# A change to a kernel

A Trainium2 kernel in Tile for eight cores. Each change is traced through the code before it is run; then its result is given, and at the end why.

## The inputs

From the reference program:

~~~python
kernel_name = 'mk_decoder_postln_d1_seqx_r8_7f679b'
~~~

The reference program's inputs, by name, type and shape, before any split over the cores:

~~~text
x: bfloat16 [16, 64, 256]
ctx_2048: bfloat16 [16, 64, 256]
L0_attn_Wq: bfloat16 [256, 256]
L0_attn_Wk: bfloat16 [256, 256]
L0_attn_Wv: bfloat16 [256, 256]
L0_attn_Wo: bfloat16 [256, 256]
L0_xattn_Wq: bfloat16 [64, 64]
L0_xattn_bq: bfloat16 [64]
L0_xattn_Wk: bfloat16 [64, 64]
L0_xattn_bk: bfloat16 [64]
L0_xattn_Wv: bfloat16 [64, 64]
L0_xattn_bv: bfloat16 [64]
L0_xattn_Wo: bfloat16 [64, 64]
L0_xattn_bo: bfloat16 [64]
L0_ffn_rms_weight: bfloat16 [256]
L0_ffn_router_w: bfloat16 [256, 8]
L0_ffn_w_gate: bfloat16 [8, 256, 128]
L0_ffn_w_up: bfloat16 [8, 256, 128]
L0_ffn_w_down: bfloat16 [8, 128, 256]
L0_ffn_sw_gate: bfloat16 [256, 128]
L0_ffn_sw_up: bfloat16 [256, 128]
L0_ffn_sw_down: bfloat16 [128, 256]
~~~

## The kernel

This version passes the check below.

~~~python
import numpy as np
import ml_dtypes
from concourse import mybir
from concourse.libnrt import ArmIdentity
from concourse.replica_groups import get_cc_xor_peer_info
BF = mybir.dt.bfloat16
F32 = mybir.dt.float32
ALU = mybir.AluOpType
ACTF = mybir.ActivationFunctionType
ALL = ("core_a", "core_b", "hbm")
def input_shard_spec():
    return {
        "x": (ALL, None, None),
        "ctx_2048": (ALL, None, None),
    }
def _tables():
    p = np.arange(128)
    rot = np.zeros((128, 128), np.float32)
    for o in range(128):
        g, c = o // 8, o % 8
        if c < 4:
            rot[o, g * 8 + c + 4] = -1.0
        else:
            rot[o, g * 8 + c - 4] = 1.0
    par = ((p[:, None] // 16) % 2 == np.arange(2)[None, :]).astype(np.float32)
    m16 = (p[:, None] // 8 == np.arange(16)[None, :]).astype(np.float32)
    half = (p[:, None] // 64 == np.arange(2)[None, :]).astype(np.float32)
    masks = np.concatenate([par, half, m16], axis=1).astype(np.float32)
    c1 = np.concatenate([np.eye(128, dtype=np.float32), rot.T], axis=1).astype(ml_dtypes.bfloat16)
    inv = 1.0 / 10000.0 ** (np.arange(0, 8, 2, dtype=np.float32) / np.float32(8))
    f = np.arange(256, dtype=np.float32)[None, :] * inv[p % 4].astype(np.float32)[:, None]
    cs = np.stack([np.cos(f).reshape(128, 2, 128), np.sin(f).reshape(128, 2, 128)], axis=2)
    return masks, c1, cs.reshape(128, 512).astype(ml_dtypes.bfloat16)
def kernel(tc, ins, outs):
    nc = tc.nc
    out = outs[0]
    V, S, G, T, SP = nc.vector, nc.scalar, nc.gpsimd, nc.tensor, nc.sync
    tm, t1, t2 = _tables()
    mdram = nc.inline_tensor(tm, name="masktab")
    c1dram = nc.inline_tensor(t1, name="rottab")
    csdram = nc.inline_tensor(t2, name="cstab")
    with (
        tc.sbuf_pool(name="w", bufs=1) as wp,
        tc.sbuf_pool(name="pt", bufs=3) as ptp,
        tc.psum_pool(name="pa", bufs=2) as pa,
        tc.psum_pool(name="pz", bufs=1) as pz,
        tc.psum_pool(name="pb", bufs=3) as pb,
    ):
        tiles = {}
        def sb(shape, dt, name):
            if name not in tiles:
                tiles[name] = wp.tile(shape, dt, name=name)
            return tiles[name]
        def ps(shape, dt=F32):
            return pb.tile(shape, dt, name="ps")
        xb = sb([128, 256], BF, "xb")
        wq = sb([128, 2, 256], BF, "wq")
        wk = sb([128, 2, 256], BF, "wk")
        wv = sb([128, 2, 256], BF, "wv")
        wo = sb([128, 2, 256], BF, "wo")
        masks = sb([128, 20], F32, "masks")
        c1 = sb([128, 256], BF, "c1")
        cs = sb([128, 512], BF, "cs")
        ctx = sb([128, 256], BF, "ctx")
        wdup = sb([128, 4, 64], BF, "wdup")
        rows = sb([4, 128], BF, "rows")
        brow = sb([1, 2, 2, 128], BF, "brow")
        rwb = sb([128, 2, 8], BF, "rwb")
        wg = sb([128, 2, 9, 128], BF, "wg")
        wu = sb([128, 2, 9, 128], BF, "wu")
        wd = sb([128, 9, 256], BF, "wd")
        ident = sb([128, 128], BF, "ident")
        warm = sb([128, 512], BF, "warm")
        vaug = sb([128, 16, 17], BF, "vaug")
        vxa = sb([128, 2, 16, 9], BF, "vxa")
        ident32 = sb([128, 128], F32, "ident32")
        rw32 = sb([128, 2, 8], F32, "rw32")
        eps5 = sb([128, 1], F32, "eps5")
        ones1 = sb([128, 1], BF, "ones1")
        rec_all = sb([128, 48], F32, "rec_all")
        nhalf = sb([128, 2], F32, "nhalf")
        rT = c1[:, 128:256]
        par, half, m16 = masks[:, 0:2], masks[:, 2:4], masks[:, 4:20]
        def wsrc(k):
            return ins["L0_attn_W" + k][:, :].rearrange("(a p) i -> p a i", p=128)
        mine = sb([128, 256], BF, "mine")
        with tc.manual_schedule():
            V.memset(warm[:], 0.0)
            SP.dma_start(out=wq[:], in_=wsrc("q"))
            S.dma_start(out=xb[:], in_=ins["x"][:, :, :].rearrange("b s d -> (b s) d"))
            SP.dma_start(out=wk[:], in_=wsrc("k"))
            S.preload_act_table_set("natural_log_exp_and_others")
            SP.dma_start(out=wv[:], in_=wsrc("v"))
            SP.dma_start(out=masks[:], in_=mdram[:, :])
            def wdup_dma(j, k):
                SP.dma_start(
                    out=wdup[:, j, :], in_=ins["L0_xattn_W" + k][:, :].unsqueeze(0).to_broadcast([2, 64, 64])
                )
            wdup_dma(0, "k")
            SP.dma_start(out=c1[:], in_=c1dram[:, :])
            SP.dma_start(out=ctx[:], in_=ins["ctx_2048"][:, :, :].rearrange("b s d -> (b s) d"))
            SP.dma_start(out=wo[:], in_=wsrc("o"))
            SP.dma_start(out=cs[:], in_=csdram[:, :])
            wdup_dma(2, "q")
            wdup_dma(1, "v")
            wdup_dma(3, "o")
            G.memset(ident[:], 1.0)
            G.affine_select(
                out=ident[:],
                in_=ident[:],
                compare_op=ALU.is_equal,
                fill=0.0,
                base=0,
                pattern=[[-1, 128]],
                channel_multiplier=1,
            )
            for dst, k in (
                (brow[0:1, 0, 0, :], "k"),
                (brow[0:1, 1, 0, :], "q"),
                (rows[0:1, :], "v"),
                (rows[1:2, :], "o"),
            ):
                G.dma_start(
                    out=dst.rearrange("p (b o) -> p b o", b=2),
                    in_=ins["L0_xattn_b" + k][:].unsqueeze(0).unsqueeze(0).to_broadcast([1, 2, 64]),
                )
            G.dma_start(out=rows[2:4, :], in_=ins["L0_ffn_rms_weight"][:].rearrange("(k d) -> k d", k=2))
            wbd = sb([128, 4, 128], BF, "wbd")
            def blockdiag(w0, w1):
                for b in range(2):
                    G.tensor_scalar(
                        out=wbd[:, w0:w1, b * 64 : b * 64 + 64],
                        in0=wdup[:, w0:w1, :],
                        scalar1=half[:, b : b + 1],
                        scalar2=1.0,
                        op0=ALU.mult,
                        op1=ALU.mult,
                    )
            G.memset(ones1[:], 1.0)
            blockdiag(0, 1)
            brv = brow[:].rearrange("p j r (g a c) -> p j r g a c", a=2, c=4)
            for a, sign in ((0, -1.0), (1, 1.0)):
                G.tensor_scalar(
                    out=brv[:, :, 1, :, a, :],
                    in0=brv[:, :, 0, :, 1 - a, :],
                    scalar1=sign,
                    scalar2=1.0,
                    op0=ALU.mult,
                    op1=ALU.mult,
                )
            G.memset(eps5[:], 1e-5)
            G.memset(vxa[:, :, :, 8:9], 1.0)
            G.memset(nhalf[:], -0.5)
            blockdiag(1, 4)
            SP.dma_start(out=rwb[:], in_=ins["L0_ffn_router_w"][:, :].rearrange("(k p) e -> p k e", p=128))
            for t, k in ((wg, "gate"), (wu, "up")):
                if k == "up":
                    SP.dma_start(out=wd[:, 0:8, :], in_=ins["L0_ffn_w_down"][:, :, :].rearrange("e p f -> p e f"))
                    SP.dma_start(out=wd[:, 8, :], in_=ins["L0_ffn_sw_down"][:, :])
                for dk in range(2):
                    SP.dma_start(
                        out=t[:, dk, 0:8, :],
                        in_=ins["L0_ffn_w_" + k][:, dk * 128 : (dk + 1) * 128, :].rearrange("e p f -> p e f"),
                    )
                SP.dma_start(
                    out=t[:, :, 8, :], in_=ins["L0_ffn_sw_" + k][:, :].rearrange("(k p) f -> p k f", p=128)
                )
            wrm = pa.tile([128, 2, 512], F32, name="st")
            for i, n in enumerate((512, 512, 512, 512, 128)):
                T.matmul(wrm[:, i % 2, 0:n], lhsT=warm[:, 0:128], rhs=warm[:, 0:n], start=True, stop=True)
            V.memset(vaug[:, :, 16:17], 1.0)
            xT = sb([128, 2, 128], BF, "xT")
            def wtrans(w, outs):
                for ik in range(2):
                    for a in range(2):
                        T.transpose(
                            outs[ik][:, a * 128 : (a + 1) * 128], w[:, a, ik * 128 : (ik + 1) * 128], ident[:]
                        )
            def proj(wt, i, p):
                for ik in range(2):
                    T.matmul(
                        p,
                        lhsT=wt[ik][:, i * 128 : (i + 1) * 128],
                        rhs=xT[:, ik, :],
                        start=ik == 0,
                        stop=ik == 1,
                    )
            wqT = sb([128, 2, 256], BF, "wqT")
            wkT = [sb([128, 256], BF, f"wkT{ik}") for ik in range(2)]
            wvT = sb([128, 2, 256], BF, "wvT")
            woT = sb([128, 2, 256], BF, "woT")
            qm = sb([128, 2, 2, 128], BF, "qm")
            kT = sb([128, 2, 128], BF, "kT")
            p = ps([128, 2, 256], BF)
            wtrans(wq, [p[:, 0], p[:, 1]])
            V.tensor_copy(
                out=wqT[:].rearrange("p k (i a c) -> p k i a c", i=2, a=2),
                in_=p[:].rearrange("p k (a i c) -> p k i a c", a=2, i=2),
            )
            p = ps([128, 2, 128], BF)
            for ik in range(2):
                T.transpose(p[:, ik, :], xb[:, ik * 128 : (ik + 1) * 128], ident[:])
            S.copy(out=xT[:], in_=p[:])
            pk = [ps([128, 256], BF), pa.tile([128, 256], BF, name="st")]
            wtrans(wk, pk)
            for ik, copy in ((0, V.tensor_copy), (1, S.copy)):
                copy(
                    out=wkT[ik][:].rearrange("p (i a c) -> p i a c", i=2, a=2),
                    in_=pk[ik][:].rearrange("p (a i c) -> p i a c", a=2, i=2),
                )
            q0, q1 = ps([128, 128]), ps([128, 128])
            wqTs = [wqT[:, 0], wqT[:, 1]]
            proj(wqTs, 0, q0[:])
            proj(wqTs, 1, q1[:])
            p2 = ps([128, 2, 128])
            for i in range(2):
                proj(wkT, i, p2[:, i, :])
            for pr in range(2):
                V.tensor_scalar(
                    out=qm[:, pr, 0, :], in0=q0[:], scalar1=par[:, pr : pr + 1], scalar2=None, op0=ALU.mult
                )
                S.mul(out=qm[:, pr, 1, :], in_=q1[:], mul=par[:, pr : pr + 1])
            pwv = pz.tile([128, 2, 256], BF, name="z")
            wtrans(wv, [pwv[:, 0], pwv[:, 1]])
            S.copy(out=kT[:], in_=p2[:])
            V.tensor_copy(out=wvT[:], in_=pwv[:])
            wxk = sb([128, 2, 128], BF, "wxk")
            wx2 = sb([128, 4, 128], BF, "wx2")
            cols = sb([128, 4], F32, "cols")
            colsb = sb([128, 4], BF, "colsb")
            wxp = ps([128, 256])
            T.matmul(wxp[:], lhsT=wbd[:, 0, :], rhs=c1[:], start=True, stop=True)
            kr = ps([128, 2, 256])
            def krope_bias(r):
                T.matmul(
                    kr[:, r, :],
                    lhsT=brow[0:1, 0, r, :],
                    rhs=ones1[0:1, :].to_broadcast([1, 256]),
                    start=r == 0,
                    stop=False,
                )
            krope_bias(0)
            S.copy(out=wxk[:].rearrange("p r o -> p (r o)"), in_=wxp[:])
            pts = sb([128, 2, 2, 4, 64], BF, "pts")
            sts = []
            for a in range(2):
                st = pa.tile([128, 2, 512], F32, name="st")
                for i in range(2):
                    for b in range(2):
                        for jj in range(2):
                            r = 32 * (2 * a + jj)
                            T.matmul(
                                st[b * 64 : b * 64 + 64, jj, i * 128 : i * 128 + 128],
                                lhsT=kT[r : r + 32, i, b * 64 : b * 64 + 64],
                                rhs=qm[r : r + 32, :, i, b * 64 : b * 64 + 64],
                                start=True,
                                stop=True,
                            )
                sts.append(st)
            for a, sl in ((0, slice(0, 2)), (1, slice(0, 1)), (1, slice(1, 2))):
                S.activation(
                    out=pts[:, a, sl, :, :].rearrange("p j h q -> p j (h q)"),
                    in_=sts[a][:, sl, 0:256],
                    func=ACTF.Exp,
                    scale=0.25,
                )
            p = ps([128, 256])
            for ik in range(2):
                T.matmul(p[:], lhsT=xT[:, ik, :], rhs=wvT[:, ik, :], start=ik == 0, stop=ik == 1)
            for a in range(2):
                sl = slice(8 * a, 8 * a + 8)
                V.tensor_copy(out=vaug[:, sl, 0:16], in_=p[:].rearrange("p (h d) -> p h d", h=16)[:, sl, :])
            krope_bias(1)
            wop = pz.tile([128, 2, 256], BF, name="z")
            wtrans(wo, [wop[:, 0], wop[:, 1]])
            V.tensor_copy(out=woT[:], in_=wop[:])
            pc = ps([128, 4])
            T.matmul(pc[:], lhsT=rows[:], rhs=ident[0:4, 0:4], start=True, stop=True)
            S.copy(out=colsb[:], in_=pc[:])
            S.copy(out=cols[:], in_=pc[:])
            S.preload_act_table_set("abs_reciprocal_sqrt_and_small")
            kr2 = sb([128, 2, 256], F32, "kr2")
            kx = sb([128, 256], BF, "kx")
            kmask = sb([128, 16, 256], BF, "kmask")
            R = {}
            def z1_init():
                R["z1"] = pz.tile([128, 256], F32, name="z")
                T.matmul(R["z1"][:], lhsT=ident[:], rhs=xb[:], start=True, stop=False)
            rec_s = rec_all[:, 0:16]
            on = sb([128, 16, 16], BF, "on")
            oT = sb([128, 2, 128], BF, "oT")
            def self_av():
                R["o"] = o = pa.tile([128, 16, 17], F32, name="st")
                for a in range(2):
                    for h in (0, 1, 4, 5, 2, 3, 6, 7):
                        for b in range(2):
                            sl = slice(b * 64, b * 64 + 64)
                            T.matmul(
                                o[sl, 8 * a + h, :],
                                lhsT=pts[sl, a, (h // 2) % 2, (h // 4) * 2 + h % 2, :],
                                rhs=vaug[sl, 8 * a + h, :],
                                start=True,
                                stop=True,
                            )
                V.reciprocal(out=rec_s, in_=o[:, :, 16])
            def self_norm(a):
                sl = slice(8 * a, 8 * a + 8)
                V.tensor_tensor(
                    out=on[:, sl, :],
                    in0=R["o"][:, sl, 0:16],
                    in1=rec_s[:, sl].unsqueeze(2).to_broadcast([128, 8, 16]),
                    op=ALU.mult,
                )
            def self_trans():
                R["pt"] = [pa.tile([128, 128], BF, name="st") for _ in range(2)]
                for a in range(2):
                    T.transpose(
                        R["pt"][a][:], on[:, 8 * a : 8 * a + 8, :].rearrange("p h d -> p (h d)"), ident[:]
                    )
            def self_out():
                S.copy(out=oT[:, 0, :], in_=R["pt"][0][:])
                S.copy(out=oT[:, 1, :], in_=R["pt"][1][:])
                for a in range(2):
                    T.matmul(R["z1"][:], lhsT=oT[:, a, :], rhs=woT[:, a, :], start=False, stop=a == 1)
            self_av()
            z1_init()
            for r in range(2):
                T.matmul(kr[:, r, :], lhsT=wxk[:, r, :], rhs=ctx[:], start=False, stop=r == 1)
            for _ in range(3):
                T.matmul(R["z1"][:], lhsT=warm[:, 0:128], rhs=warm[:, 0:256], start=False, stop=False)
            self_norm(0)
            self_norm(1)
            V.tensor_tensor(
                out=kr2[:].rearrange("p r (a t) -> p a r t", a=2),
                in0=kr[:].rearrange("p r (a t) -> p a r t", a=2),
                in1=cs[:].rearrange("p (a r t) -> p a r t", a=2, r=2),
                op=ALU.mult,
            )
            self_trans()
            wxp = pa.tile([128, 2, 512], F32, name="st")
            T.matmul(wxp[:, 0, 0:256], lhsT=wbd[:, 2, :], rhs=c1[:], start=True, stop=True)
            for a, w in enumerate((1, 3)):
                T.matmul(wxp[:, 0, 256 + a * 128 : 384 + a * 128], lhsT=wbd[:, w, :], rhs=ident[:], start=True, stop=True)
            self_out()
            S.copy(out=wx2[:].rearrange("p w o -> p (w o)"), in_=wxp[:, 0, :])
            G.tensor_tensor(out=kx[:], in0=kr2[:, 0, :], in1=kr2[:, 1, :], op=ALU.add)
            for j in range(6):
                G.tensor_scalar(
                    out=kmask[:, j, :],
                    in0=kx[:],
                    scalar1=m16[:, j : j + 1],
                    scalar2=1.0,
                    op0=ALU.mult,
                    op1=ALU.mult,
                )
            def kmask_v(j):
                V.tensor_scalar(
                    out=kmask[:, j, :], in0=kx[:], scalar1=m16[:, j : j + 1], scalar2=None, op0=ALU.mult
                )
            def ln_stats(zs, name):
                st = sb([128, len(zs), 6], F32, name + "_st")
                for i, z in enumerate(zs):
                    V.bn_stats(out=st[:, i, :], in_=z)
                mv = sb([128, 2], F32, name + "_mv")
                V.bn_aggr(out=mv[:], in_=st[:])
                return mv
            def rstd(mv, scale, bias, name):
                r = sb([128, 1], F32, name + "_rs")
                S.activation(
                    out=r[:], in_=mv[:, 1:2], func=ACTF.Abs_reciprocal_sqrt, bias=bias[:], scale=scale
                )
                return r
            def center(dst, z, mv):
                V.tensor_scalar(out=dst, in0=z, scalar1=mv[:, 0:1], scalar2=None, op0=ALU.subtract)
            def norm(dst, z, mv, r):
                V.tensor_scalar(
                    out=dst, in0=z, scalar1=mv[:, 0:1], scalar2=r[:], op0=ALU.subtract, op1=ALU.mult
                )
            def scaled(dst, zc, r):
                V.tensor_scalar(out=dst, in0=zc, scalar1=r[:], scalar2=None, op0=ALU.mult)
            x1h = sb([128, 256], BF, "x1h")
            zc1 = sb([128, 256], F32, "zc1")
            def ln1_stats():
                mv = ln_stats([R["z1"][:]], "ln1")
                r = rstd(mv, 1.0, eps5, "ln1")
                center(zc1[:, 128:256], R["z1"][:, 128:256], mv)
                norm(x1h[:, 0:128], R["z1"][:, 0:128], mv, r)
                R["mv1"] = mv
                return r
            r1 = ln1_stats()
            S.preload_act_table_set("natural_log_exp_and_others")
            def q_bias():
                R["q"] = []
                for _ in range(2):
                    qr = ps([128, 1, 2, 128])
                    for r in range(2):
                        T.matmul(
                            qr[:, 0, r, :],
                            lhsT=brow[0:1, 1, r, :],
                            rhs=ones1[0:1, :].to_broadcast([1, 128]),
                            start=r == 0,
                            stop=False,
                        )
                    R["q"].append(qr)
            q_bias()
            vp = pa.tile([128, 2, 128], F32, name="st")
            for st in range(2):
                T.matmul(vp[:, st, :], lhsT=ctx[:, st * 128 : st * 128 + 128], rhs=wx2[:, 2, :], start=True, stop=True)
            S.copy(out=vxa[:, :, :, 0:8], in_=vp[:].rearrange("p s (j c) -> p s j c", c=8))
            wrm2 = pa.tile([128, 512], F32, name="st")
            def spin2(n):
                for i in range(n):
                    T.matmul(wrm2[:], lhsT=warm[:, 0:128], rhs=warm[:], start=True, stop=True)
            spin2(3)
            x1l = sb([128, 256], BF, "x1l")
            qr2 = sb([128, 2, 2, 128], F32, "qr2")
            qx = sb([128, 256], BF, "qx")
            def tsl(tt):
                return slice(tt * 128, tt * 128 + 128)
            def qrope_mm(tt):
                for r in range(2):
                    T.matmul(R["q"][tt][:, 0, r, :], lhsT=wx2[:, r, :], rhs=x1h[:, tsl(tt)], start=False, stop=r == 1)
            def qrope_dve(tt):
                V.tensor_tensor(
                    out=qr2[:, tt, :, :].rearrange("p r t -> p (r t)"),
                    in0=R["q"][tt][:, 0, :, :].rearrange("p r t -> p (r t)"),
                    in1=cs[:, tt * 256 : tt * 256 + 256],
                    op=ALU.mult,
                )
                V.tensor_tensor(out=qx[:, tsl(tt)], in0=qr2[:, tt, 0, :], in1=qr2[:, tt, 1, :], op=ALU.add)
            def x1_low():
                center(zc1[:, 0:128], R["z1"][:, 0:128], R["mv1"])
                V.scalar_tensor_tensor(
                    out=x1l[:], in0=zc1[:], scalar=r1[:], in1=x1h[:], op0=ALU.mult, op1=ALU.subtract
                )
            qrope_mm(0)
            spin2(1)
            scaled(x1h[:, tsl(1)], zc1[:, tsl(1)], r1)
            qrope_dve(0)
            qrope_mm(1)
            spin2(2)
            qrope_dve(1)
            for j in range(6, 16):
                kmask_v(j)
            x1_low()
            wds = sb([128, 9], F32, "wds")
            wdm = sb([128, 9], F32, "wdm")
            wdc = sb([128, 9, 256], BF, "wdc")
            for sl in (slice(0, 4), slice(4, 9)):
                V.tensor_reduce(out=wds[:, sl], in_=wd[:, sl, :], op=ALU.add, axis=mybir.AxisListType.X)
                G.tensor_scalar(
                    out=wdm[:, sl], in0=wds[:, sl], scalar1=-1.0 / 256, scalar2=1.0, op0=ALU.mult, op1=ALU.mult
                )
            def wd_center(eng, e):
                eng.tensor_scalar(
                    out=wdc[:, e, :], in0=wd[:, e, :], scalar1=1.0, scalar2=wdm[:, e : e + 1], op0=ALU.mult, op1=ALU.add
                )
            for e in range(3, 9):
                wd_center(G, e)
            pxs, oxs = {}, {}
            def x_scores(n):
                tt, jg = n // 4, n % 4
                step = 2 if n in (0, 7) else 4
                sxs = {}
                for jj in range(4):
                    if jj == 0 or n == 0 and jj == 2:
                        shape = [128, 2 if n == 0 else 4, 2, 128]
                        sx = ps(shape) if n == 0 and jj == 0 else pa.tile(shape, F32, name="st")
                        base = jj
                    if jj % step == 0:
                        sxs[jj] = sx[:, jj - base : jj - base + step]
                    for st in range(2):
                        T.matmul(
                            sx[:, jj - base, st, :],
                            lhsT=kmask[:, jg * 4 + jj, st * 128 : st * 128 + 128],
                            rhs=qx[:, tsl(tt)],
                            start=True,
                            stop=True,
                        )
                px = ptp.tile([128, 4, 2, 128], BF, name="px")
                for j0 in range(0, 4, step):
                    S.activation(
                        out=px[:, j0 : j0 + step], in_=sxs[j0], func=ACTF.Exp, scale=float(1.0 / np.sqrt(8.0))
                    )
                pxs[n] = px
            def x_av(n):
                tt, jg = n // 4, n % 4
                if jg == 0 or n == 7:
                    R["ox"] = ps([128, 16 if tt == 0 else (4 if n == 7 else 12), 9])
                    R["ox0"] = 4 * jg
                o0 = jg * 4 - R["ox0"]
                oxs[tt, jg // 3 if tt == 1 else 0] = R["ox"]
                for jj in range(4):
                    for st in range(2):
                        T.matmul(
                            R["ox"][:, o0 + jj, :],
                            lhsT=pxs[n][:, jj, st, :],
                            rhs=vxa[:, st, jg * 4 + jj, :],
                            start=st == 0,
                            stop=st == 1,
                        )
            rec_x = rec_all[:, 16:48].rearrange("p (a j) -> p a j", a=2)
            onx = sb([128, 2, 128], BF, "onx")
            oTx = sb([128, 2, 128], BF, "oTx")
            st2 = sb([128, 2, 6], F32, "ln2_st")
            def x_norm(tt, part=0):
                j0, nj = (0, 16) if tt == 0 else ((0, 12), (12, 4))[part]
                ox, rec = oxs[tt, part], rec_x[:, tt, j0 : j0 + nj]
                V.reciprocal(out=rec, in_=ox[:, :, 8])
                V.tensor_tensor(
                    out=onx[:, tt, j0 * 8 : (j0 + nj) * 8].rearrange("p (j c) -> p j c", c=8),
                    in0=ox[:, :, 0:8],
                    in1=rec.unsqueeze(2).to_broadcast([128, nj, 8]),
                    op=ALU.mult,
                )
            def spin_z2(tt, n):
                for _ in range(n):
                    T.matmul(R["z2", tt][:], lhsT=warm[:, 0:128], rhs=warm[:, 0:128], start=False, stop=False)
            def x_trans(tt):
                pt = ps([128, 128], BF)
                T.transpose(pt[:], onx[:, tt, :], ident[:])
                V.tensor_copy(out=oTx[:, tt, :], in_=pt[:])
            def x_out(tt):
                T.matmul(R["z2", tt][:], lhsT=wx2[:, 3, :], rhs=oTx[:, tt, :], start=False, stop=True)
                V.bn_stats(out=st2[:, tt, :], in_=R["z2", tt][:])
            x_scores(0)
            x_scores(1)
            x_scores(2)
            def z2_init(tt, parts=(0, 1)):
                if 0 in parts:
                    z = pz.tile([128, 128], F32, name="z") if tt == 0 else ps([128, 128])
                    R["z2", tt] = z
                    T.matmul(z[:], lhsT=ident[:], rhs=x1h[:, tsl(tt)], start=True, stop=False)
                    T.matmul(
                        z[:], lhsT=wx2[:, 3, :], rhs=colsb[:, 0:1].to_broadcast([128, 128]), start=False, stop=False
                    )
                if 1 in parts:
                    z = R["z2", tt]
                    T.matmul(
                        z[:], lhsT=ident[:], rhs=colsb[:, 1:2].to_broadcast([128, 128]), start=False, stop=False
                    )
                    T.matmul(z[:], lhsT=ident[:], rhs=x1l[:, tsl(tt)], start=False, stop=False)
            x_av(0)
            x_scores(3)
            x_av(1)
            z2_init(0, (0,))
            x_scores(4)
            x_av(2)
            z2_init(0, (1,))
            x_scores(5)
            x_av(3)
            x_norm(0)
            V.tensor_copy(out=ident32[:], in_=ident[:])
            V.tensor_copy(out=rw32[:], in_=rwb[:])
            for e in range(3):
                wd_center(V, e)
            x_scores(6)
            x_av(4)
            x_scores(7)
            S.preload_act_table_set("silu_and_others")
            x_trans(0)
            z2_init(1)
            spin_z2(0, 2)
            x_out(0)
            x_av(5)
            x_av(6)
            x_norm(1, 0)
            spin_z2(1, 5)
            x_av(7)
            wrm3 = pa.tile([128, 2, 512], F32, name="st")
            def spin3(n):
                for i in range(n):
                    T.matmul(wrm3[:, i % 2, :], lhsT=warm[:, 0:128], rhs=warm[:], start=True, stop=True)
            spin3(2)
            x_norm(1, 1)
            cl = sb([128, 48], F32, "cl")
            bad = sb([128, 48], BF, "bad")
            flag = sb([1, 1], mybir.dt.int32, "flag")
            G.tensor_scalar(out=cl[:], in0=rec_all[:], scalar1=1e-30, scalar2=1e30, op0=ALU.max, op1=ALU.min)
            x_trans(1)
            spin3(1)
            x_out(1)
            V.tensor_tensor(out=bad[:], in0=cl[:], in1=rec_all[:], op=ALU.not_equal)
            spin3(1)
            pf = pa.tile([1, 48], F32, name="st")
            T.matmul(pf[:], lhsT=ones1[:], rhs=bad[:], start=True, stop=True)
            spin3(1)
            def tail(fast):
                mv2 = sb([128, 2], F32, "ln2_mv")
                V.bn_aggr(out=mv2[:], in_=st2[:])
                zc2 = sb([128, 256], F32, "zc2")
                x2b = sb([128, 256], BF, "x2b")
                hT = sb([128, 2, 128], BF, "hT")
                hT32 = sb([128, 2, 128], F32, "hT32")
                vv = sb([128, 2], F32, "vv")
                rr = sb([128, 2], F32, "rr")
                rh, r2 = rr[:, 0:1], rr[:, 1:2]
                rh5 = sb([128, 2], F32, "rh5")
                hp = []
                for k in range(2):
                    center(zc2[:, tsl(k)], R["z2", k][:], mv2)
                    p = ps([128, 128])
                    T.transpose(p[:], zc2[:, tsl(k)], ident32[:])
                    hp.append(p)
                G.tensor_scalar(
                    out=vv[:, 0:1], in0=mv2[:, 1:2], scalar1=1.0 + 1e-6, scalar2=1e-11, op0=ALU.mult, op1=ALU.add
                )
                G.tensor_scalar(out=vv[:, 1:2], in0=mv2[:, 1:2], scalar1=1e-5, scalar2=1.0, op0=ALU.add, op1=ALU.mult)
                G.tensor_tensor(out=rr[:], in0=vv[:], in1=nhalf[:], op=ALU.pow)
                for i, c in enumerate((0.5, -0.5)):
                    G.tensor_scalar(out=rh5[:, i : i + 1], in0=rh, scalar1=c, scalar2=1.0, op0=ALU.mult, op1=ALU.mult)
                for k in range(2):
                    V.tensor_scalar(out=hT[:, k, :], in0=hp[k][:], scalar1=cols[:, 2 + k : 3 + k], scalar2=None, op0=ALU.mult)
                    S.mul(out=hT32[:, k, :], in_=hp[k][:], mul=cols[:, 2 + k : 3 + k])
                if fast:
                    V.tensor_reduce(out=flag[:], in_=pf[:], op=ALU.max, axis=mybir.AxisListType.X)
                G.tensor_scalar(out=x2b[:], in0=zc2[:], scalar1=r2, scalar2=1.0, op0=ALU.mult, op1=ALU.mult)
                def expert_mm(bank, slots):
                    for k in range(2):
                        for n, (o, w, e, ne) in enumerate(slots):
                            T.matmul(
                                bank[:, o : o + ne, :],
                                lhsT=hT[:, k, :],
                                rhs=w[:, k, e : e + ne, :],
                                start=k == 0 and n == 0,
                                stop=k == 1 and n == len(slots) - 1,
                            )
                def silu(g, ne, src):
                    sg = sb([128, ne, 128], BF, f"sg{g}")
                    S.activation(out=sg[:], in_=src[:], func=ACTF.Silu, scale=rh)
                    return sg
                au = sb([128, 9, 128], BF, "au")
                aw = sb([128, 9, 128], BF, "aw")
                m8 = sb([128, 8], F32, "m8")
                nb = sb([128, 1], F32, "nb")
                m05 = sb([128, 8], F32, "m05")
                th = sb([128, 8], F32, "th")
                lgs = sb([128, 8], F32, "lgs")
                wr = sb([128, 8], F32, "wr")
                wdiag = sb([128, 9, 128], BF, "wdiag")
                gt0 = pa.tile([128, 4, 128], F32, name="st")
                expert_mm(gt0, [(0, wg, 0, 4)])
                lg = ps([128, 8])
                for k in range(2):
                    T.matmul(lg[:], lhsT=hT32[:, k, :], rhs=rw32[:, k, :], start=k == 0, stop=k == 1)
                gu2 = ps([128, 2, 128])
                expert_mm(gu2, [(0, wg, 8, 1), (1, wu, 8, 1)])
                sg0 = silu(0, 4, gt0)
                sg2 = silu(2, 1, gu2[:, 0:1, :])
                V.max(out=m8[:], in_=lg[:])
                V.tensor_copy(out=lgs[:], in_=lg[:])
                V.tensor_scalar(out=nb[:], in0=m8[:, 0:1], scalar1=m8[:, 1:2], scalar2=rh5[:, 1:2], op0=ALU.add, op1=ALU.mult)
                V.tensor_scalar(out=m05[:], in0=lgs[:], scalar1=m8[:, 1:2], scalar2=rh5[:, 0:1], op0=ALU.is_ge, op1=ALU.mult)
                S.activation(out=th[:], in_=lgs[:], func=ACTF.Tanh, scale=rh, bias=nb[:])
                V.tensor_tensor(out=au[:, 8:9, :], in0=sg2[:], in1=gu2[:, 1:2, :], op=ALU.mult)
                V.scalar_tensor_tensor(out=wr[:], in0=th[:], scalar=1.0, in1=m05[:], op0=ALU.add, op1=ALU.mult)
                for e in (8, *range(3, 8)):
                    G.tensor_scalar(
                        out=wdiag[:, e, :],
                        in0=ident[:],
                        scalar1=wr[:, e : e + 1] if e < 8 else rh,
                        scalar2=1.0,
                        op0=ALU.mult,
                        op1=ALU.mult,
                    )
                up0 = ps([128, 4, 128])
                expert_mm(up0, [(0, wu, 0, 4)])
                gt1 = pa.tile([128, 4, 128], F32, name="st")
                expert_mm(gt1, [(0, wg, 4, 4)])
                sg1 = silu(1, 4, gt1)
                up1 = pa.tile([128, 4, 128], F32, name="st")
                expert_mm(up1, [(0, wu, 4, 4)])
                z3 = pz.tile([128, 256], F32, name="z")
                T.matmul(z3[:], lhsT=ident[:], rhs=x2b[:], start=True, stop=False)
                def glu(e0, ne):
                    g, up, sg = (0, up0, sg0) if e0 < 4 else (1, up1, sg1)
                    sl = slice(e0 - 4 * g, e0 - 4 * g + ne)
                    V.tensor_tensor(out=au[:, e0 : e0 + ne, :], in0=sg[:, sl, :], in1=up[:, sl, :], op=ALU.mult)
                def trans(e0, ne):
                    at = ps([128, ne, 128])
                    for i in range(ne):
                        e = e0 + i
                        T.matmul(
                            at[:, i, :],
                            lhsT=au[:, e, :],
                            rhs=wdiag[:, e, :],
                            start=True,
                            stop=True,
                        )
                    return at
                def evac(copy, at, e0, ne):
                    copy(out=aw[:, e0 : e0 + ne, :], in_=at[:])
                def down(e0, ne):
                    for e in range(e0, e0 + ne):
                        T.matmul(z3[:], lhsT=aw[:, e, :], rhs=wdc[:, e, :], start=False, stop=e == 7)
                at8 = trans(8, 1)
                glu(0, 4)
                for e in range(3):
                    V.tensor_scalar(
                        out=wdiag[:, e, :], in0=ident[:], scalar1=wr[:, e : e + 1], scalar2=None, op0=ALU.mult
                    )
                evac(S.copy, at8, 8, 1)
                glu(4, 2)
                at0 = trans(0, 2)
                at2 = trans(2, 2)
                evac(S.copy, at0, 0, 2)
                evac(S.copy, at2, 2, 2)
                S.preload_act_table_set("abs_reciprocal_sqrt_and_small")
                glu(6, 2)
                down(8, 1)
                at4 = trans(4, 2)
                evac(V.tensor_copy, at4, 4, 2)
                down(0, 1)
                at6 = trans(6, 2)
                evac(V.tensor_copy, at6, 6, 2)
                down(1, 1)
                down(2, 2)
                down(4, 2)
                down(6, 2)
                if fast:
                    R["bad"] = nc.values_load(
                        flag[0:1, 0:1],
                        engines=[
                            mybir.EngineType.PE,
                            mybir.EngineType.DVE,
                            mybir.EngineType.Activation,
                            mybir.EngineType.Pool,
                        ],
                        min_val=0,
                        max_val=128,
                    )
                sq = sb([128, 256], F32, "sq")
                ss = sb([128, 1], F32, "ss")
                r3 = sb([128, 1], F32, "r3")
                zc3 = sb([128, 128], F32, "zc3")
                S.activation(out=sq[:], in_=z3[:], func=ACTF.Square, accum_out=ss[:])
                V.tensor_copy(out=zc3[:], in_=z3[:, tsl(1)])
                S.activation(
                    out=r3[:], in_=ss[:], func=ACTF.Abs_reciprocal_sqrt, bias=eps5[:], scale=1.0 / 256
                )
                V.tensor_scalar(out=mine[:, tsl(0)], in0=z3[:, tsl(0)], scalar1=r3[:], scalar2=None, op0=ALU.mult)
                S.mul(out=mine[:, tsl(1)], in_=zc3[:], mul=r3[:])
            tail(True)
        with tc.If(R["bad"] != 0):
            sp = sb([128, 8, 2, 64], BF, "sp")
            sd = sb([128, 8, 64], F32, "sd")
            smx = sb([128, 8], F32, "smx")
            V.memset(sp[:], 0.0)
            for a in range(2):
                s0 = pa.tile([128, 2, 512], F32, name="st")
                for jj in range(2):
                    r = 32 * (2 * a + jj)
                    for i in range(2):
                        for pr in range(2):
                            for b in range(2):
                                T.matmul(
                                    s0[b * 64 : b * 64 + 64, jj, (i * 2 + pr) * 64 : (i * 2 + pr + 1) * 64],
                                    lhsT=qm[r : r + 32, pr, i, b * 64 : b * 64 + 64],
                                    rhs=kT[r : r + 32, i, b * 64 : b * 64 + 64],
                                    start=True,
                                    stop=True,
                                )
                for jj in range(2):
                    s0v = s0[:, jj, 0:256].rearrange("p (h k) -> p h k", k=64)
                    sl = slice(jj * 4, jj * 4 + 4)
                    V.tensor_reduce(out=smx[:, sl], in_=s0v, op=ALU.max, axis=mybir.AxisListType.X)
                    V.tensor_tensor(
                        out=sd[:, sl, :],
                        in0=s0v,
                        in1=smx[:, sl].unsqueeze(2).to_broadcast([128, 4, 64]),
                        op=ALU.subtract,
                    )
                for b in range(2):
                    S.activation(
                        out=sp[b * 64 : b * 64 + 64, :, b, :], in_=sd[b * 64 : b * 64 + 64], func=ACTF.Exp, scale=0.25
                    )
                for jj in range(2):
                    tp = ps([128, 4, 128], BF)
                    for h in range(4):
                        T.transpose(tp[:, h, :], sp[:, jj * 4 + h, :, :].rearrange("p b k -> p (b k)"), ident[:])
                    for b in range(2):
                        V.tensor_copy(
                            out=pts[b * 64 : b * 64 + 64, a, jj, :, :],
                            in_=tp[b * 64 : b * 64 + 64, :, b * 64 : b * 64 + 64],
                        )
            z1_init()
            self_av()
            self_norm(0)
            self_norm(1)
            self_trans()
            self_out()
            r1 = ln1_stats()
            q_bias()
            scaled(x1h[:, tsl(1)], zc1[:, tsl(1)], r1)
            x1_low()
            for tt in range(2):
                qrope_mm(tt)
                qrope_dve(tt)
            xd = sb([128, 4, 256], F32, "xd")
            xe = sb([128, 4, 256], BF, "xe")
            xmx = sb([128, 4], F32, "xmx")
            for tt in range(2):
                z2_init(tt)
                for n in range(4 * tt, 4 * tt + 4):
                    sx = pa.tile([128, 4, 256], F32, name="st")
                    for jj in range(4):
                        T.matmul(
                            sx[:, jj, :], lhsT=qx[:, tsl(tt)], rhs=kmask[:, (n % 4) * 4 + jj, :], start=True, stop=True
                        )
                    V.tensor_reduce(out=xmx[:], in_=sx[:], op=ALU.max, axis=mybir.AxisListType.X)
                    V.tensor_tensor(
                        out=xd[:], in0=sx[:], in1=xmx[:].unsqueeze(2).to_broadcast([128, 4, 256]), op=ALU.subtract
                    )
                    S.activation(out=xe[:], in_=xd[:], func=ACTF.Exp, scale=float(1.0 / np.sqrt(8.0)))
                    px = ptp.tile([128, 4, 2, 128], BF, name="px")
                    tp = pa.tile([128, 4, 2, 128], BF, name="st")
                    for jj in range(4):
                        for st in range(2):
                            T.transpose(tp[:, jj, st, :], xe[:, jj, st * 128 : st * 128 + 128], ident[:])
                    V.tensor_copy(out=px[:], in_=tp[:])
                    pxs[n] = px
                    x_av(n)
                for part in range(1 + tt):
                    x_norm(tt, part)
                x_trans(tt)
                x_out(tt)
            tail(False)
        every = sb([128, 8, 256], BF, "every")
        ov = out[:, :, :].rearrange("b s d -> (b s) d").rearrange("(r p) f -> p r f", p=128)
        routes = {}
        for k in range(512):
            arm = ArmIdentity(k, n=512)
            routes[k] = get_cc_xor_peer_info(arm.logical, arm.logical % 8, node_id_4=arm.node_id_4)
        arrivals = {}
        for k in range(512):
            arm = ArmIdentity(k, n=512)
            home, rank = (arm.node_id_4, arm.logical // 8), arm.logical % 8
            if rank:
                arrivals[home, rank] = routes[k].peer_dma_mask.bit_count()
        pieces = (slice(1, 3), slice(4, 6), slice(3, 7, 3), slice(7, 8))
        ranks = [range(8)[sl] for sl in pieces]
        with tc.collective(replica_groups=[list(range(8))], shared_outs=[every[:]], sems=len(pieces)) as cc:
            for arm in tc.SwitchCoreId([mybir.EngineType.Pool, mybir.EngineType.SP], n=512):
                home, rank = (arm.node_id_4, arm.logical // 8), arm.logical % 8
                if rank:
                    to = routes[int(arm)]
                    (g,) = [g for g, rs in enumerate(ranks) if rank in rs]
                    cc.remote_dma(
                        every[:, rank, :],
                        mine[:],
                        remote_sem=cc.sems[g],
                        pid=to.peer_pid,
                        routing_id=to.peer_routing_id,
                        dma_engine_mask=to.peer_dma_mask,
                    )
                else:
                    cc.wait_entry_barrier(synchronizes=[every[:, 1:8, :]])
                    SP.dma_start(out=ov[:, 0, :], in_=mine[:])
                    for g, sl in enumerate(pieces):
                        cc.wait_inc(cc.sems[g], sum(arrivals[home, r] for r in ranks[g]), acquire=[every[:, sl, :]])
                    for sl in pieces:
                        SP.dma_start(out=ov[:, sl, :], in_=every[:, sl, :])
~~~

## The check

Each version is built for the chip and then run in the instruction-level simulator with its race detector on. The run must end, and the outputs must be finite and agree with the reference within bounds. A version can fail by a data race, a semaphore race, a deadlock, NaN or inf, wrong values, a read of memory that it has not written, or a refusal by the build. The simulator fills memory that was never written with NaN and refuses most reads of bytes that still belong to an earlier tile. Tile gives a tile its slot at its first write; tiles of one tag take their slots in the order in which the code first writes them, while other ready work may be reordered; a deadlock over slots is found when the kernel is built.

## Change 1, to the kernel above

~~~diff
--- before.py
+++ after.py
@@ -73,8 +73,6 @@
         warm = sb([128, 512], BF, "warm")
         vaug = sb([128, 16, 17], BF, "vaug")
         vxa = sb([128, 2, 16, 9], BF, "vxa")
-        ident32 = sb([128, 128], F32, "ident32")
-        rw32 = sb([128, 2, 8], F32, "rw32")
         eps5 = sb([128, 1], F32, "eps5")
         ones1 = sb([128, 1], BF, "ones1")
         rec_all = sb([128, 48], F32, "rec_all")
@@ -443,6 +441,19 @@
             for j in range(6, 16):
                 kmask_v(j)
             x1_low()
+            rwf = sb([128, 2, 8], F32, "rwf")
+            rwh = sb([128, 2, 8], BF, "rwh")
+            rwl = sb([128, 2, 8], BF, "rwl")
+            def w_fold(eng, dst, src, k, dims):
+                eng.tensor_scalar(
+                    out=dst[:, k].rearrange(dims), in0=src[:, k].rearrange(dims), scalar1=cols[:, 2 + k : 3 + k], scalar2=1.0, op0=ALU.mult, op1=ALU.mult
+                )
+            for k in range(2):
+                w_fold(G, wg, wg, k, "p e f -> p (e f)")
+            for k in range(2):
+                w_fold(G, rwf, rwb, k, "p e -> p e")
+            G.tensor_copy(out=rwh[:], in_=rwf[:])
+            G.tensor_tensor(out=rwl[:], in0=rwf[:], in1=rwh[:], op=ALU.subtract)
             wds = sb([128, 9], F32, "wds")
             wdm = sb([128, 9], F32, "wdm")
             wdc = sb([128, 9, 256], BF, "wdc")
@@ -550,21 +561,21 @@
             x_scores(5)
             x_av(3)
             x_norm(0)
-            V.tensor_copy(out=ident32[:], in_=ident[:])
-            V.tensor_copy(out=rw32[:], in_=rwb[:])
-            for e in range(3):
-                wd_center(V, e)
+            for k in range(2):
+                w_fold(V, wu, wu, k, "p e f -> p (e f)")
             x_scores(6)
             x_av(4)
             x_scores(7)
             S.preload_act_table_set("silu_and_others")
             x_trans(0)
+            for e in range(2):
+                wd_center(V, e)
             z2_init(1)
             spin_z2(0, 2)
-            x_out(0)
             x_av(5)
             x_av(6)
             x_norm(1, 0)
+            x_out(0)
             spin_z2(1, 5)
             x_av(7)
             wrm3 = pa.tile([128, 2, 512], F32, name="st")
@@ -577,6 +588,7 @@
             bad = sb([128, 48], BF, "bad")
             flag = sb([1, 1], mybir.dt.int32, "flag")
             G.tensor_scalar(out=cl[:], in0=rec_all[:], scalar1=1e-30, scalar2=1e30, op0=ALU.max, op1=ALU.min)
+            wd_center(G, 2)
             x_trans(1)
             spin3(1)
             x_out(1)
@@ -588,20 +600,28 @@
             def tail(fast):
                 mv2 = sb([128, 2], F32, "ln2_mv")
                 V.bn_aggr(out=mv2[:], in_=st2[:])
+                zh = sb([128, 256], BF, "zh")
+                zl = sb([128, 256], BF, "zl")
                 zc2 = sb([128, 256], F32, "zc2")
                 x2b = sb([128, 256], BF, "x2b")
                 hT = sb([128, 2, 128], BF, "hT")
-                hT32 = sb([128, 2, 128], F32, "hT32")
+                hTl = sb([128, 2, 128], BF, "hTl")
                 vv = sb([128, 2], F32, "vv")
                 rr = sb([128, 2], F32, "rr")
                 rh, r2 = rr[:, 0:1], rr[:, 1:2]
                 rh5 = sb([128, 2], F32, "rh5")
                 hp = []
                 for k in range(2):
-                    center(zc2[:, tsl(k)], R["z2", k][:], mv2)
-                    p = ps([128, 128])
-                    T.transpose(p[:], zc2[:, tsl(k)], ident32[:])
+                    center(zh[:, tsl(k)], R["z2", k][:], mv2)
+                    p = ps([128, 128], BF)
+                    T.transpose(p[:], zh[:, tsl(k)], ident[:])
                     hp.append(p)
+                for k in range(2):
+                    S.copy(out=hT[:, k, :], in_=hp[k][:])
+                    V.scalar_tensor_tensor(
+                        out=zl[:, tsl(k)], in0=R["z2", k][:], scalar=mv2[:, 0:1], in1=zh[:, tsl(k)], op0=ALU.subtract, op1=ALU.subtract
+                    )
+                hp = None
                 G.tensor_scalar(
                     out=vv[:, 0:1], in0=mv2[:, 1:2], scalar1=1.0 + 1e-6, scalar2=1e-11, op0=ALU.mult, op1=ALU.add
                 )
@@ -609,14 +629,10 @@
                 G.tensor_tensor(out=rr[:], in0=vv[:], in1=nhalf[:], op=ALU.pow)
                 for i, c in enumerate((0.5, -0.5)):
                     G.tensor_scalar(out=rh5[:, i : i + 1], in0=rh, scalar1=c, scalar2=1.0, op0=ALU.mult, op1=ALU.mult)
-                for k in range(2):
-                    V.tensor_scalar(out=hT[:, k, :], in0=hp[k][:], scalar1=cols[:, 2 + k : 3 + k], scalar2=None, op0=ALU.mult)
-                    S.mul(out=hT32[:, k, :], in_=hp[k][:], mul=cols[:, 2 + k : 3 + k])
                 if fast:
                     V.tensor_reduce(out=flag[:], in_=pf[:], op=ALU.max, axis=mybir.AxisListType.X)
-                G.tensor_scalar(out=x2b[:], in0=zc2[:], scalar1=r2, scalar2=1.0, op0=ALU.mult, op1=ALU.mult)
-                def expert_mm(bank, slots):
-                    for k in range(2):
+                def expert_mm(bank, slots, ks=(0, 1)):
+                    for k in ks:
                         for n, (o, w, e, ne) in enumerate(slots):
                             T.matmul(
                                 bank[:, o : o + ne, :],
@@ -639,12 +655,18 @@
                 wr = sb([128, 8], F32, "wr")
                 wdiag = sb([128, 9, 128], BF, "wdiag")
                 gt0 = pa.tile([128, 4, 128], F32, name="st")
-                expert_mm(gt0, [(0, wg, 0, 4)])
-                lg = ps([128, 8])
+                expert_mm(gt0, [(0, wg, 0, 4)], (0,))
+                lp = ps([128, 2, 128], BF)
                 for k in range(2):
-                    T.matmul(lg[:], lhsT=hT32[:, k, :], rhs=rw32[:, k, :], start=k == 0, stop=k == 1)
+                    T.transpose(lp[:, k, :], zl[:, tsl(k)], ident[:])
+                V.tensor_copy(out=hTl[:], in_=lp[:])
+                expert_mm(gt0, [(0, wg, 0, 4)], (1,))
                 gu2 = ps([128, 2, 128])
                 expert_mm(gu2, [(0, wg, 8, 1), (1, wu, 8, 1)])
+                lg = ps([128, 8])
+                terms = [(x, y, k) for x, y in ((hT, rwh), (hT, rwl), (hTl, rwh)) for k in range(2)]
+                for n, (x, y, k) in enumerate(terms):
+                    T.matmul(lg[:], lhsT=x[:, k, :], rhs=y[:, k, :], start=n == 0, stop=n == 5)
                 sg0 = silu(0, 4, gt0)
                 sg2 = silu(2, 1, gu2[:, 0:1, :])
                 V.max(out=m8[:], in_=lg[:])
@@ -652,10 +674,8 @@
                 V.tensor_scalar(out=nb[:], in0=m8[:, 0:1], scalar1=m8[:, 1:2], scalar2=rh5[:, 1:2], op0=ALU.add, op1=ALU.mult)
                 V.tensor_scalar(out=m05[:], in0=lgs[:], scalar1=m8[:, 1:2], scalar2=rh5[:, 0:1], op0=ALU.is_ge, op1=ALU.mult)
                 S.activation(out=th[:], in_=lgs[:], func=ACTF.Tanh, scale=rh, bias=nb[:])
-                V.tensor_tensor(out=au[:, 8:9, :], in0=sg2[:], in1=gu2[:, 1:2, :], op=ALU.mult)
-                V.scalar_tensor_tensor(out=wr[:], in0=th[:], scalar=1.0, in1=m05[:], op0=ALU.add, op1=ALU.mult)
-                for e in (8, *range(3, 8)):
-                    G.tensor_scalar(
+                def w_diag(eng, e):
+                    eng.tensor_scalar(
                         out=wdiag[:, e, :],
                         in0=ident[:],
                         scalar1=wr[:, e : e + 1] if e < 8 else rh,
@@ -663,6 +683,11 @@
                         op0=ALU.mult,
                         op1=ALU.mult,
                     )
+                w_diag(G, 8)
+                G.tensor_tensor(out=zc2[:], in0=zh[:], in1=zl[:], op=ALU.add)
+                G.tensor_scalar(out=x2b[:], in0=zc2[:], scalar1=r2, scalar2=1.0, op0=ALU.mult, op1=ALU.mult)
+                for e in range(3, 8):
+                    w_diag(G, e)
                 up0 = ps([128, 4, 128])
                 expert_mm(up0, [(0, wu, 0, 4)])
                 gt1 = pa.tile([128, 4, 128], F32, name="st")
@@ -693,28 +718,29 @@
                 def down(e0, ne):
                     for e in range(e0, e0 + ne):
                         T.matmul(z3[:], lhsT=aw[:, e, :], rhs=wdc[:, e, :], start=False, stop=e == 7)
-                at8 = trans(8, 1)
-                glu(0, 4)
+                glu(0, 2)
+                V.scalar_tensor_tensor(out=wr[:], in0=th[:], scalar=1.0, in1=m05[:], op0=ALU.add, op1=ALU.mult)
+                glu(2, 2)
                 for e in range(3):
-                    V.tensor_scalar(
-                        out=wdiag[:, e, :], in0=ident[:], scalar1=wr[:, e : e + 1], scalar2=None, op0=ALU.mult
-                    )
-                evac(S.copy, at8, 8, 1)
+                    w_diag(V, e)
+                at0 = trans(0, 2)
+                evac(S.copy, at0, 0, 2)
+                V.tensor_tensor(out=au[:, 8:9, :], in0=sg2[:], in1=gu2[:, 1:2, :], op=ALU.mult)
                 glu(4, 2)
-                at0 = trans(0, 2)
                 at2 = trans(2, 2)
-                evac(S.copy, at0, 0, 2)
                 evac(S.copy, at2, 2, 2)
                 S.preload_act_table_set("abs_reciprocal_sqrt_and_small")
+                at8 = trans(8, 1)
+                evac(V.tensor_copy, at8, 8, 1)
                 glu(6, 2)
-                down(8, 1)
+                down(0, 2)
                 at4 = trans(4, 2)
                 evac(V.tensor_copy, at4, 4, 2)
-                down(0, 1)
+                down(2, 1)
+                down(8, 1)
                 at6 = trans(6, 2)
                 evac(V.tensor_copy, at6, 6, 2)
-                down(1, 1)
-                down(2, 2)
+                down(3, 1)
                 down(4, 2)
                 down(6, 2)
                 if fast:
~~~

### Trace

1. Hunks in order.
- Setup: `ident32` and `rw32` leave.
- After `x1_low()`: SBUF tiles `rwf`, `rwh`, `rwl` arrive, with `w_fold`. GpSimd folds `cols` into `wg` in place and into `rwf`, then splits `rwf` into two bf16 parts.
- Around `x_norm(0)`: the fp32 copies go, VectorE folds `wu`, `wd_center(V, 0..1)` comes after `x_trans(0)`, and `x_out(0)` moves behind `x_norm(1, 0)`.
- Before `x_trans(1)`: `wd_center(G, 2)`.
- Head of `tail`: `zh`, `zl`, `hTl` arrive, `hT32` goes; the transposes become bf16 in tag `ps`; `x2b` is moved.
- Gate: `expert_mm` gets `ks`; a `lp` tile in tag `ps`; `lg` becomes six matmuls.
- Router: `w_diag` is defined; `w_diag(G, 8)`, `zc2`, `x2b`, then `w_diag(G, e)` for 3..7. The write of `wr` and of `au[:, 8:9]` leave this place.
- Expert end: `glu(0, 2)`, the write of `wr`, `glu(2, 2)`, `w_diag(V, 0..2)`, and reordered `trans`, `evac`, `down`.

2. Fold operands. Are `cols[:, 2:4]` written before `w_fold`? `S.copy(out=cols[:], in_=pc[:])` stands far above. `pc` is rows transposed by a 4×4 identity; rows 2 and 3 hold the two halves of the rms weight. For k=0, `wg[:, 0]` is [128, 9, 128], flattened to 1152 columns, in place with equal input and output, all SBUF. `rwf[:, k]` is [128, 8] fp32. GpSimd touches no PSUM. `rwl = rwf - rwh` reads both after their writes. Every consumer of `wg` and `wu` is in `tail`, after the folds, so the weight is applied once to each. Legal.

3. Is the norm weight applied once in the second tail too? The folds stand outside `tail`, and both tails now take `hT` without `cols`. Consistent.

4. `wd_center`: e 3..8 on GpSimd, 0 and 1 on VectorE, 2 on GpSimd. All nine are written before `down`, and `wdm` was written earlier. Covered.

5. Move of `x_out(0)`. It writes `R["z2", 0]` with `stop=True` after `spin_z2(0, 2)`, and `bn_stats` fills `st2[:, 0]`. `bn_aggr` comes in `tail`. `oTx[:, 0]` is written by `x_trans(0)`. Order kept.

6. Slots of tag `ps` (three). Before the tail the live one is `R["z2", 1]`. Then the two `p` tiles: z2, p0, p1 make three. `lp` is the fourth; does it get a slot? `S.copy(out=hT[:, k, :], in_=hp[k][:])` is the only read of each `p` and precedes the first `lp` transpose; the `zl` instruction for k=1 is the last read of z2. Those reads depend only on `mv2`, `zh` and the transposes, none on `lp`. Next come `gu2`, `lg`, `up0`: `lp` ends at the `hTl` copy, `lg` at the `lgs` copy. Then `at0` wants a slot while `gu2` and `up0` are held; `lg` is free. `at2` takes the slot of `up0`, whose last read is `glu(2, 2)`, or that of `gu2`, whose last read is the `au[:, 8:9]` product; both precede `trans(2, 2)`. No cycle.

7. PSUM operand rules. `zl` is a `scalar_tensor_tensor` with `in0` in PSUM and `in1=zh` in SBUF: one PSUM tensor input, which the Trainium skill's PSUM page allows. The bf16 transposes write 128 contiguous columns each, whole aligned pairs; the two in `lp` start at bytes 0 and 256. Fine.

8. `gt0` accumulation: k=0 has `start=True`, k=1 has `stop=True`. In between, TensorE only writes `lp`, in another tag's bank, so the `gt0` bits are untouched. `lg`: n=0 starts, n=5 stops, terms (hT,rwh), (hT,rwl), (hTl,rwh). `gu2` is finished before `lg`. Fine.

9. `wr`: who writes it before the first read? The tile is `wr = sb([128, 8], F32, "wr")`, first made in `tail(True)`. In the trace order the added lines are
`w_diag(G, 8)` — reads `rh`, since e is 8, and `rh` comes from the `rr` pow above; fine.
`for e in range(3, 8): w_diag(G, e)` — e=3 reads `scalar1=wr[:, 3:4]`, e=5 reads `wr[:, 5:6]`, e=7 reads `wr[:, 7:8]`.
The only write is
`V.scalar_tensor_tensor(out=wr[:], in0=th[:], scalar=1.0, in1=m05[:], op0=ALU.add, op1=ALU.mult)`,
and it now stands after `glu(0, 2)`, which is after `up0`, `gt1`, `silu(1, 4, gt1)`, `up1` and the `z3` start.

10. Could another line fill `wr` earlier? The old write, just above the old loop, is a removed line of the diff. No memset of `wr` exists, and the name occurs nowhere outside `tail`; `tail(True)` is the first call. So there is none.

11. Could Tile order the GpSimd reads behind the VectorE write anyway? Dependencies come from the access history at the moment each instruction is recorded. The five reads find no earlier writer, so they get no wait on VectorE; the later write gets a write-after-read edge on them instead. The reads therefore come first on every schedule, against a tile that has not had its first write and so has no slot with its own data. The scalars are unwritten bytes.

12. If the reads were let through, `wdiag[:, 3..7]` would carry NaN into `at2`, `at4`, `at6` and `z3`. That is a consequence of the same fault, met later.

13. The VectorE `w_diag(V, 0..2)` stand after the `wr` write and are sound.

14. `down`: 0, 1, 2, 8, 3, 4, 5, 6, 7, each behind its `evac`; `stop` falls on e=7, the last. `au[:, 8]` is written before `trans(8, 1)`, and `wdiag[:, 8]` by GpSimd early. Sound.

15. Weighing: slots, banks, folds and accumulation hold up. The certain fault is the read of `wr` by the five GpSimd `w_diag` instructions ahead of its only write in `tail(True)`. It should be met as a read of memory never written, before any NaN reaches an output; a refusal at build over the unwritten tile, or NaN on the way, is less likely as the reported form.

Verdict before the run: it reads memory that it has not written, or goes out of bounds (chance of passing: 3 in 100).

### Result

The version read memory that it had not written, or went out of bounds.

~~~text
concourse.bass_interp.WorkerFailure: Worker process crashed during simulation: 1 (exit code 1), 2 (exit code 1), 3 (exit code 1), 4 (exit code 1), 5 (exit code 1), 6 (exit code 1), 7 (exit code 1), 8 (exit code 1)
Worker 1 raised RuntimeError: Attempt to read data for sbuf tensor wr_671 (id: 95) accessed memory that's uninitialized
(The other workers' errors are in this exception's `raised`, and on stderr.)
~~~

## Trying a fix

Step 9 found this fault: `wr_671` (id 95) in worker 1's error is the tile `wr`, read by the GpSimd loop `w_diag(G, e)` for e 3 to 7 before its only write. The repair puts that write after the Tanh, ahead of every reader, which also keeps stale weights out of `tail(False)`.

~~~diff
--- before.py
+++ after.py
@@ -675,4 +675,5 @@
                 V.tensor_scalar(out=m05[:], in0=lgs[:], scalar1=m8[:, 1:2], scalar2=rh5[:, 0:1], op0=ALU.is_ge, op1=ALU.mult)
                 S.activation(out=th[:], in_=lgs[:], func=ACTF.Tanh, scale=rh, bias=nb[:])
+                V.scalar_tensor_tensor(out=wr[:], in0=th[:], scalar=1.0, in1=m05[:], op0=ALU.add, op1=ALU.mult)
                 def w_diag(eng, e):
                     eng.tensor_scalar(
@@ -720,5 +721,4 @@
                         T.matmul(z3[:], lhsT=aw[:, e, :], rhs=wdc[:, e, :], start=False, stop=e == 7)
                 glu(0, 2)
-                V.scalar_tensor_tensor(out=wr[:], in0=th[:], scalar=1.0, in1=m05[:], op0=ALU.add, op1=ALU.mult)
                 glu(2, 2)
                 for e in range(3):
~~~

Both inputs, `th` and `m05`, are written before the new place, so all eight `wr` readers follow its write in both tails. No tile is added and no PSUM slot changes its order; VectorE only waits for the Tanh, which needs nothing issued later. What remains is a second fault that the crash hid, chiefly rounding: `wg` and `wu` are folded in bf16 and the router runs on split bf16 terms. Chance of passing: 91 in 100.

The patched version passed the check.

The run confirms that the repair clears the read and that the folds, the split router terms and the new order agree with the reference within bounds; the patched version was not run on a chip. The patch cures the fault. It gives up the late place of the `wr` write: VectorE now waits for the Tanh before `glu(0, 2)`. The five `w_diag(G, e)` calls could instead move behind the late write.

## Why change 1 failed

The rule that decides the case is that a read needs a write recorded before it: Tile takes dependencies from the access history, so a write placed later gives an earlier reader nothing to wait for. It comes from the code and the message. In the first kernel the loop `for e in (8, *range(3, 8))` stood directly behind the write of `wr`. A chip would be harmed too: GpSimd would scale `ident` by stale SBUF bytes, giving wrong router weights for experts 3 to 7 (not run).

The trace in hindsight. The forecast before the run was right, by the true cause. Steps 9 to 11 decided it, and they hold.

Step 6 reaches the right conclusion about the three `ps` slots with one detail wrong: `up0` need not be held when `at0` wants a slot, because its last read, `glu(2, 2)`, already stands before `trans(0, 2)`. That frees one slot more.

A deadlock over slots is found when the kernel is built, and the failing version was built and reached the simulator, so step 6's "No cycle" is borne out. The patched version passed, which bears out that the slots, folds and accumulation groups hid no second fault that the check can see.

To carry over. When a change moves a write of a tile later in the code, list every reader of that tile on every engine, loops over a helper included, and check that each is still recorded after the write whose value it needs.
